# A change to a kernel

A Trainium2 kernel in raw Bass. Each change is traced through the code before it is run; then its result is given, and at the end why.

## The inputs

The reference program's inputs, by name, type and shape:

~~~text
L0_attn_hidden_states: float32 [4, 1024, 256]
L0_attn_ln_weight: float32 [256]
L0_attn_in_proj_w: float32 [1216, 256]
L0_attn_conv_w: float32 [640, 4]
L0_attn_conv_b: float32 [640]
L0_attn_dt_bias: float32 [64]
L0_attn_A_log: float32 [64]
L0_attn_D: float32 [64]
L0_attn_norm_weight: float32 [512]
L0_attn_out_proj_w: float32 [256, 512]
L0_ffn_gate_w: float32 [64, 256]
L0_ffn_experts_w1: float32 [64, 176, 256]
L0_ffn_experts_w2: float32 [64, 256, 176]
L0_ffn_shared_gate_up: float32 [704, 256]
L0_ffn_shared_down: float32 [256, 352]
~~~

## The kernel

This version passes the check below. Parts that the changes do not touch are left out, as marked.

~~~python
import numpy as np
import concourse.bass as bass
from concourse import mybir
from contextlib import ExitStack, contextmanager
F32 = mybir.dt.float32
ALU = mybir.AluOpType
ACT = mybir.ActivationFunctionType
B, T, H = 4, 1024, 256
CI, NS, NH, P = 512, 64, 64, 8
TAPS, CH = 4, 32
EPS = 1e-5
TILE = 128
NT = B * T // TILE
HALF = TILE // 2
# ... lines 15 to 18 left out
CT = TILE // CH
HQ = 4
HG = NH // HQ
GT = 4
NG = NT // GT
NE, EI, TOPK = 64, 176, 6
EK = EI // 2
SI = 2 * EI
SB = -(-SI // 128)
REGION = B * T
ROW = H + 3 * TOPK
PAGE = GT * TILE
PAGES = NE + B * T * TOPK // PAGE
FILL = PAGES * PAGE // (4 * NT)
# ... lines 33 to 36 left out
LEAD = 4
SLOTS = 8
def done(n, back=0):
    return n + 1 + LEAD - back
def wait_alone(eng, sem, value, passed):
    eng.wait_ge(sem, value)
    eng.sem_inc(passed, 1)
@contextmanager
def loop_semaphores(nc, names):
    with ExitStack() as ctx:
        sems = {name: ctx.enter_context(nc.semaphore(name)) for name in names.split()}
        with nc.Block() as block:
            @block.vector
            def _(dve):
                for s in sems.values():
                    dve.sem_inc(s, LEAD)
        yield sems
        with nc.Block() as block:
            @block.vector
# ... lines 56 to 64 stand in the diff
    NQ = NT // QT
    W = QT * NH
# ... lines 67 to 73 stand in the diff
        s = {name: once("p1_" + name) for name in names.split()}
        x_loaded = [once(f"p1_x_loaded{q}") for q in range(X)]
        xin = sb("p1_x", [128, X, GT, H])
        xl = sb("p1_xl", [128, 2, GT, H])
# ... lines 78 to 90 stand in the diff
        def group(a, g):
            return a[:, g * GT:(g + 1) * GT]
        @block.sync
        def _(sp):
            def load(g):
                if g >= X:
                    sp.wait_ge(s["normed"], g - X + 1)
                sp.dma_start(xin[:, g % X], group(x_tiles, g)).then_inc(x_loaded[g % X], 16)
            for g in range(X):
                load(g)
            for name in late:
                sp.dma_start(c[name][:], src[name]).then_inc(s["late_loaded"], 16)
            for g in range(X, NG):
# ... lines 104 to 111 stand in the diff
                q = g % 2
                dve.wait_ge(x_loaded[g % X], 16 * (g // X + 1))
                if g >= 2:
                    dve.wait_ge(s["normed"], g - 1)
                for t in range(GT):
                    last = nc.vector.bn_stats(st[:, q, t, :], xin[:, g % X, t, :])
# ... lines 118 to 126 left out
            def biases(g):
# ... lines 128 to 132 left out
                nc.vector.scalar_tensor_tensor(group(res["nbias"], g), mv[:, q, :, 0], -1.0, group(res["rstd"], g),
                                               ALU.mult, ALU.mult).then_inc(s["kept_stats"], 1)
            def add_bias(g):
                dve.wait_ge(s["dt_done"], g + 1)
                nc.vector.tensor_tensor(group(res["dt"], g), ps_dt[g % 2][:],
                                        c["dt_bias"][:, None, :].to_broadcast([128, GT, NH]),
# ... lines 139 to 142 left out
            def softplus(n):
# ... lines 144 to 153 left out
                nc.vector.scalar_tensor_tensor(res["dA"][:, n * QT:(n + 1) * QT, :], res["dt"][:, n * QT:(n + 1) * QT, :], -1.0,
                                               c["a_log"][:, None, :].to_broadcast([128, QT, NH]),
                                               ALU.mult, ALU.mult).then_inc(s["dA"], 1)
            def fold_dt(n):
                z = piece("dt", n)
                dve.wait_ge(s["exps0"], n + 1)
                nc.vector.scalar_tensor_tensor(piece("to_end", n), piece("to_end", n), 0.25, z, ALU.mult, ALU.mult)\
                    .then_inc(s["states_dt"], 1)
                dve.wait_ge(s["dA"], n + 1)
# ... lines 163 to 170 left out
                        last = nc.vector.tensor_scalar(c["w_dt"][:, k, :], c["w_dt"][:, k, :], c["ln_w"][:, k:k + 1], None,
                                                       ALU.mult)
# ... lines 173 to 191 left out
        def _(pool):
# ... lines 193 to 207 left out
            for g in range(NG):
                powers(g)
                if g == 2:
                    pool.wait_ge(s["late_loaded"], 16 * len(late))
# ... lines 212 to 215 left out
                if g >= 4:
                    b = g - 4
                    nc.gpsimd.tensor_scalar(c["w_out"][:, b, :], c["w_out"][:, b, :], c["norm_w"][:, b:b + 1], None, ALU.mult)
                    last = nc.gpsimd.tensor_scalar(kept["skip_diag"][:, b, :], c["ident"][:], c["skip"][:, b:b + 1], 0.5,
# ... lines 220 to 222 left out
        def _(act):
            def norm(g):
# ... lines 225 to 228 left out
                for t in range(GT):
                    last = nc.scalar.activation(xl[:, q, t, :], xin[:, g % X, t, :], ACT.Identity,
                                                bias=small[:, q, 3, t:t + 1], scale=small[:, q, 2, t:t + 1])
                last.then_inc(s["normed"], 1)
            def keep_xT(g):
                for k in range(KH):
                    act.wait_ge(s["turned"], KH * g + k + 1)
                    nc.scalar.activation(group(res["tokT"], g)[:, :, k, :],
                                         ps_turn[(KH * g + k) % 3][:].rearrange("p (a b) -> p a b", a=GT), ACT.Copy)                        .then_inc(s["kept_xT"], 1)
# ... lines 238 to 241 left out
                nc.scalar.activation(e[:, n], e[:, n], ACT.Exp, scale=-1.0).then_inc(s["small_exp"], 1)
            def log(n):
                act.wait_ge(s["one_more"], n + 1)
                nc.scalar.activation(lg[:, n], u[:, n], ACT.Ln).then_inc(s["log"], 1)
            def decay_exps(n):
# ... lines 247 to 257 stand in the diff
                if g < NG:
                    norm(g)
                if g == 0:
                    act.wait_ge(s["early_loaded"], 16 * len(early))
                    nc.scalar.activation(c["a_log"][:], c["a_log"][:], ACT.Exp).then_inc(s["a_exp"], 1)
                if 1 <= g < NG + 1:
# ... lines 264 to 275 left out
        def _(pe):
            def turn(g):
# ... lines 278 to 281 left out
                for k in range(KH):
# ... lines 283 to 285 left out
                    for t in range(GT):
                        last = nc.tensor.transpose(ps_turn[i % 3][:, t * TILE:(t + 1) * TILE],
                                                   xl[:, q, t, k * 128:(k + 1) * 128], c["ident"][:])
                    last.then_inc(s["turned"], 1)
            def dt(g):
# ... lines 291 to 294 left out
                for t in range(GT):
                    for k in range(KH):
                        last = nc.tensor.matmul(ps_dt[g % 2][:, t, :], res["tokT"][:, g * GT + t, k, :], c["w_dt"][:, k, :],
                                                start=(k == 0), stop=(k == KH - 1))
                last.then_inc(s["dt_done"], 1)
            def decay_sums(n):
                pe.wait_ge(s["dA"], n + 1)
                for k, name in enumerate(("later", "whole0", "whole1")):
                    i = 3 * n + k
# ... lines 304 to 317 stand in the diff
                if 1 <= g < NG + 1:
                    dt(g - 1)
                if g in (7, 8):
                    decay_sums(g - 7)
# ... lines 322 to 333 stand in the diff
            return ctx.enter_context(nc.sbuf_tensor(name, shape, F32))
        def bank(name):
            return ctx.enter_context(nc.psum_tensor(name, [128, 512], F32))
        xw = kept["xw"]
        acc = sb("acc", [128, NB, 2, HALF])
        th = sb("th", [128, NB, TILE])
        cv = sb("cv", [128, 2, NB, 2, HALF])
        gate = sb("gate", [128, 2, CI])
        gth = gate
        cx = kept["cx"]
# ... lines 344 to 355 stand in the diff
        ysq = et
        skip_diag = kept["skip_diag"]
        xin = sb("xin", [128, 2, H])
        xl = sb("xl", [128, 2, H])
        small = sb("small", [128, 2, 4])
        pa, pb, pc, pd, pg, ph = (bank(f"bank_{k}") for k in ("xbc", "bc", "out", "x", "diag", "off"))
        ring = [bank("ring0"), bank("ring1")]
        parts = (range(0, 2), range(2, NB))
        projected = [pa[:, 0:128], pa[:, 128:256], pb[:, 128:256], pb[:, 256:384], pb[:, 0:128]]
        cb = pb[:, 0:TILE].rearrange("p (b j l) -> p b j l", b=2, j=2)
        off = ph[:].rearrange("p (k b j l) -> p k b j l", k=XB, b=2, j=2)
# ... lines 367 to 380 stand in the diff
            def tokens(n):
                return [res["tokT"][:, bass.ds(n, 1), k, :].rearrange("p a b -> p (a b)") for k in range(KH)]
            def project_xbc(n, part):
                xt = tokens(n)
                pe.wait_ge(s[("gate", "cb_masked")[part]], done(n, 1))
                for b in parts[part]:
                    for k in range(KH):
                        last = nc.tensor.matmul(projected[b], c["w_xbc"][:, k, b * 128:(b + 1) * 128], xt[k],
                                                start=(k == 0), stop=(k == KH - 1))
                last.then_inc(s[("proj_x0", "proj_xbc")[part]], 1)
            def project_gate(n):
                xt = tokens(n)
                pe.wait_ge(s["tap0"], done(n))
                for b in range(XB):
                    for k in range(KH):
                        last = nc.tensor.matmul(pa[:, b * 128:(b + 1) * 128], c["w_gate"][:, k, b * 128:(b + 1) * 128],
                                                xt[k], start=(k == 0), stop=(k == KH - 1))
                last.then_inc(s["proj_gate"], 1)
            def turn(n, q):
                xbc = cv[:, q].rearrange("p a b c -> p a (b c)")
                pe.wait_ge(s["xbc"], done(n))
                nc.tensor.transpose(pb[:, 0:128], xbc[:, XB, :], c["ident"][:]).then_inc(s["turned_bc"], 1)
                pe.wait_ge(s["e_exp"], done(n, 1))
                for b in range(XB):
                    last = nc.tensor.transpose(pd[:, b * 128:(b + 1) * 128], xbc[:, b, :], c["ident"][:])
                last.then_inc(s["turned_x"], 1)
            def c_times_b(n, q):
                pe.wait_ge(s["moved_bc"], done(n))
                pe.wait_ge(s["b_kept"], done(n))
                for j in range(2):
# ... lines 411 to 431 stand in the diff
                pe.wait_ge(s["spread"], done(n))
                pe.wait_ge(s["y_both"], done(n, 1))
                if 0 in chunks:
                    for b in range(XB):
                        nc.tensor.matmul(pg[:, 128 * b:128 * b + 128], skip_diag[:, b, :], xbc[:, b, :],
                                         start=(b == 0), stop=False)
                for ch in chunks:
                    pe.wait_ge(s[f"m{ch}"], done(n))
                    for g in range(HG):
                        last = nc.tensor.matmul(pg[32 * (g % 4):32 * (g % 4) + 32,
                                                   128 * (g // 4) + CH * ch:128 * (g // 4) + CH * ch + CH],
                                                xbd[:, q, ch, g, :], m[:, q, ch, g, :], start=False,
                                                stop=(ch == CT - 1 and g >= HG - 4))
                if CT - 1 in chunks:
                    last.then_inc(s["y_diag"], 1)
            def states(n, q, j):
# ... lines 448 to 456 left out
                for b in range(2):
                    ch, rows = 2 * b + j, slice(CH * (2 * b + j), CH * (2 * b + j) + CH)
                    last = nc.tensor.matmul(ring[j][NS * b:NS * b + NS, :], bn[rows, q, :], xdec[rows, q, :],
                                            start=True, stop=True)
                last.then_inc(s[f"s{j}"], 1)
            def project_out(n, q):
                pe.wait_ge(s["y_gated"], done(n))
                pe.wait_ge(s["attn"], done(n, 1))
                for b in range(XB):
                    last = nc.tensor.matmul(pc[:, 0:H], y[:, q, b * 128:(b + 1) * 128], c["w_out"][:, b, :],
                                            start=(b == 0), stop=(b == XB - 1))
                pe.wait_ge(s["y_sq"], done(n))
                for b in range(XB):
# ... lines 470 to 483 stand in the diff
                within_chunks(n, q, (2, 3))
                if ahead > 0:
                    turn(n + 1, 1 - q)
                states(n, q, 0)
                if ahead > 0:
                    c_times_b(n + 1, 1 - q)
                if ahead > 1:
                    project_xbc(n + 2, 0)
                states(n, q, 1)
            project_xbc(0, 0)
            project_xbc(0, 1)
            project_gate(0)
# ... lines 496 to 507 stand in the diff
            def newest_tap(n, q):
                act.wait_ge(s["taps_halo"], done(n, 2))
                act.wait_ge(s["xbc"], done(n, 1))
                for blocks, ready, sem in zip(parts, ("proj_x0", "proj_xbc"), ("tap0", "tap1")):
                    act.wait_ge(s[ready], done(n))
                    for b in blocks:
                        src = projected[b].rearrange("p (a t) -> p a t", a=2)
                        nc.scalar.activation(xw[:, q, b, :, TAPS - 1:], src, ACT.Copy)
                        last = nc.scalar.activation(acc[:, b], src, ACT.Identity,
                                                    bias=c["conv_b"][:, b:b + 1], scale=c["conv_w"][:, b, TAPS - 1:TAPS])
# ... lines 518 to 526 left out
            def keep_b(n, q):
                act.wait_ge(s["turned_bc"], done(n))
                act.wait_ge(s["s1"], done(n, 2))
                nc.scalar.activation(bn[:, q], pb[:, 0:NS], ACT.Copy).then_inc(s["b_kept"], 1)
            def chunk_exps(n, chunks):
                for ch in chunks:
                    act.wait_ge(s[f"d{ch}"], done(n))
                    nc.scalar.activation(ring[ch % 2][:], ring[ch % 2][:], ACT.Exp).then_inc(s[f"e{ch}"], 1)
            def spread(n, q):
                act.wait_ge(s["x_dt"], done(n))
                act.wait_ge(s["y_diag"], done(n, 2))
                for ch in range(CT):
                    for h in range(HQ):
                        src = xdt[CH * ch:CH * ch + CH, q, :].rearrange("p (g h c) -> p g h c", h=HQ, c=P)[:, :, h, :]
                        last = nc.scalar.activation(xbd[CH * h:CH * h + CH, q, ch, :, P * h:P * h + P], src, ACT.Copy)
                last.then_inc(s["spread"], 1)
            def token_exps(n, q):
                act.wait_ge(s["e_sum"], done(n))
                act.wait_ge(s["out_done"], done(n, 2))
                nc.scalar.activation(et[:, q], pd[:], ACT.Exp).then_inc(s["e_exp"], 1)
            def layer_input(n, q, it):
                act.wait_ge(s[f"x_loaded{q}"], 16 * it + 16 + LEAD)
                act.wait_ge(s["attn"], done(n, 2))
                nc.scalar.activation(xl[:, q], xin[:, q], ACT.Identity, bias=res["nbias"][:, bass.ds(n, 1)],
                                     scale=res["rstd"][:, bass.ds(n, 1)]).then_inc(s["xl"], 1)
# ... lines 552 to 554 left out
            def tile_round(n, q, it, ahead=2):
                token_exps(n, q)
                chunk_exps(n, (2, 3))
                if ahead > 0:
                    conv_tanh(n + 1)
                    gate_tanh(n + 1, 1 - q)
                    keep_b(n + 1, 1 - q)
                    spread(n + 1, 1 - q)
                layer_input(n, q, it)
                if ahead > 1:
                    newest_tap(n + 2, q)
                if ahead > 0:
                    chunk_exps(n + 1, (0, 1))
                squares(n, q)
# ... lines 569 to 572 left out
            spread(0, 0)
            newest_tap(1, 1)
            chunk_exps(0, (0, 1))
            tile_round(0, 0, 0)
            with act.Fori(0, NT // 2 - 2) as it:
                tile_round(2 * it + 1, 1, it)
                tile_round(2 * it + 2, 0, it + 1)
            for n in range(NT - 3, NT):
# ... lines 581 to 610 stand in the diff
                sems = (("tap0", "tap0_older0", "tap0_older1", "conv0"), ("tap1", "tap1_older0", "tap1_older1", "conv"))[part]
                for k in range(TAPS - 1):
                    dve.wait_ge(s[sems[k]], done(n))
                    for b in parts[part]:
                        last = nc.vector.scalar_tensor_tensor(acc[:, b], xw[:, q, b, :, k:k + HALF],
                                                              c["conv_w"][:, b, k:k + 1], acc[:, b],
# ... lines 617 to 621 left out
                nc.vector.tensor_copy(xw[:, q, :, :, 0:TAPS - 1], xw[:, q, :, :, HALF:HALF + TAPS - 1])\
# ... lines 623 to 627 left out
            def silu_conv(n, q):
                dve.wait_ge(s["conv_tanh"], done(n))
                dve.wait_ge(s["y_diag"], done(n, 2))
# ... lines 631 to 634 left out
            def move_bc(n, q):
# ... lines 636 to 638 left out
                for b in range(2):
                    ct = xbc[NS:2 * NS, XB, HALF * b:HALF * b + HALF].rearrange("p (a b) -> p a b", a=2)
                    nc.vector.tensor_copy(cx[NS * b:NS * b + NS, q, :, b, :], ct)
                    bt = xbc[0:NS, XB, HALF * b:HALF * b + HALF].rearrange("p (a b) -> p a b", a=2)
                    last = nc.vector.tensor_copy(brep[NS * b:NS * b + NS, q],
                                                 bt[:, :, None, :].to_broadcast([NS, 2, HQ, CH]))
                last.then_inc(s["moved_bc"], 1)
            def scale_x(n, q):
                dve.wait_ge(s["turned_x"], done(n))
                dve.wait_ge(s["spread"], done(n, 2))
                px = pd[:].rearrange("p (h c) -> p h c", c=P)
                for out, by, sem in ((xdt, "dt", "x_dt"), (xdec, "to_end", "x_dec")):
                    if sem == "x_dec":
                        dve.wait_ge(s["s1"], done(n, 2))
                    f = res[by][:, bass.ds(n, 1), :].rearrange("p a b -> p (a b)")
                    nc.vector.tensor_tensor(out[:, q].rearrange("p (h c) -> p h c", c=P), px,
                                            f[:, :, None].to_broadcast([128, NH, P]), ALU.mult).then_inc(s[sem], 1)
            def mask_cb(n, q):
                dve.wait_ge(s["cb_done"], done(n))
                nc.vector.tensor_tensor(cbm[:, q], pb[:, 0:TILE].rearrange("p (a b) -> p a b", a=CT),
                                        c["until32q"][:, None, :].to_broadcast([128, CT, CH]), ALU.mult)\
                    .then_inc(s["cb_masked"], 1)
            def weigh(n, q, chunks):
                dve.wait_ge(s["cb_masked"], done(n))
# ... lines 663 to 670 stand in the diff
                f = res[f"decay{j}"][:, bass.ds(n, 1), :].rearrange("p a b -> p (a b)")
                dve.wait_ge(s[f"y_off{j}"], done(n))
                dve.wait_ge(s["state0" if j else "state1"], done(n) if j else done(n, 2))
                nc.vector.tensor_tensor(st, st, f[:, :, None].to_broadcast([128, NH, P]), ALU.mult)\
                    .then_inc(s[f"decayed{j}"], 1)
            def add_state(n, q, j):
                dve.wait_ge(s[f"decayed{j}"], done(n))
                dve.wait_ge(s[f"s{j}"], done(n))
                nc.vector.tensor_tensor(state[:, q], state[:, q], ring[j][:], ALU.add).then_inc(s[f"state{j}"], 1)
# ... lines 680 to 685 left out
            def gated_y(n, q):
                dve.wait_ge(s["y_scaled"], done(n))
                dve.wait_ge(s["y_diag"], done(n))
# ... lines 689 to 693 left out
            def mean_square(n, q):
                dve.wait_ge(s["out_done"], done(n))
                nc.vector.tensor_scalar(small[:, q, 0:1], pc[:, H:H + 1], 1.0 / CI, EPS, ALU.mult, ALU.add)\
                    .then_inc(s["ms_eps"], 1)
            def add_input(n, q):
                dve.wait_ge(s["rms"], done(n))
                dve.wait_ge(s["xl"], done(n))
# ... lines 701 to 703 left out
            def tile_round(n, q, ahead=True, behind=True):
                if ahead:
                    older_taps(n + 1, 1 - q, 0)
                weigh(n, q, (0, 1))
                if ahead:
                    older_taps(n + 1, 1 - q, 1)
                if behind:
                    mean_square(n - 1, 1 - q)
                weigh(n, q, (2, 3))
                if ahead:
                    silu_conv(n + 1, 1 - q)
                    move_bc(n + 1, 1 - q)
                if behind:
                    add_input(n - 1, 1 - q)
                if ahead:
                    scale_x(n + 1, 1 - q)
                    silu_gate(n + 1, 1 - q)
                decay_state(n, q, 0)
                add_state(n, q, 0)
                if ahead:
                    mask_cb(n + 1, 1 - q)
                decay_state(n, q, 1)
                scale_off(n, q)
                add_state(n, q, 1)
                gated_y(n, q)
# ... lines 729 to 742 left out
def route(nc, once, c, tok, x_tiles, x_rows):
# ... lines 744 to 749 left out
    with ExitStack() as ctx:
        def sb(name, shape, dt=F32):
            return ctx.enter_context(nc.sbuf_tensor(name, shape, dt))
        s = {name: once("p3_" + name) for name in names.split()}
        x_loaded = [once(f"p3_x_loaded{q}") for q in range(2)]
        xin = sb("p3_x", [128, 2, GT, H])
# ... lines 756 to 774 left out
        slot, row, scattered = tok["scatter_to"], tok["row"], tok["scattered"]
# ... lines 776 to 786 left out
        def _(sp):
            for n in range(NG):
                if n >= 2:
                    sp.wait_ge(s["x2"], n - 1)
                sp.dma_start(xin[:, n % 2], group(x_tiles, n)).then_inc(x_loaded[n % 2], 16)
        @block.vector
        def _(dve):
# ... lines 794 to 808 left out
            def add_attention(n):
                dve.wait_ge(s["a_norm"], n + 1)
                dve.wait_ge(x_loaded[n % 2], 16 * (n // 2 + 1))
                nc.vector.tensor_tensor(group(tok["x2"], n), an[:], xin[:, n % 2], ALU.add).then_inc(s["x2"], 1)
# ... lines 813 to 817 left out
            def hidden(n, b):
                rows, r, i = blocks[b][1], (n * SB + b) % 2, n * SB + b
# ... lines 820 to 1010 left out
        def _(act):
# ... lines 1012 to 1049 left out
            def gate_tanh(n, b):
                rows = blocks[b][1]
# ... lines 1052 to 1079 left out
        def _(pe):
# ... lines 1081 to 1098 left out
            def gate_up(n, b):
                i, rows = n * SB + b, blocks[b][1]
# ... lines 1101 to 1119 left out
                nc.tensor.matmul(cnt[:, 0:GT * NE], c["before"][:], sel[:, n % 2].rearrange("p a b -> p (a b)"),
                                 start=True, stop=False)
# ... lines 1122 to 1137 left out
def scatter_rows(nc, tok, n, tiles):
    r = n % 4
    for t in tiles:
        for k in range(TOPK):
            nc.gpsimd.indirect_dma_start(tok["x_rows"], bass.IndirectOffsetOnAxis(ap=tok["scatter_to"][:, r, t, k:k + 1], axis=0),
                                         tok["row"][:, r, t, :], None).then_inc(tok["scattered"][n], 16)
def tables(nc, once, c, tok, tab_ints, tab_floats):
    I32 = mybir.dt.int32
    J = MAXT // 128
    names = ("step counted ints_ready floats_ready ints_stored floats_stored ints_loaded floats_loaded")
    with ExitStack() as ctx:
        def sb(name, shape, dt=F32):
            return ctx.enter_context(nc.sbuf_tensor(name, shape, dt))
# ... lines 1151 to 1153 left out
        end = sb("p4_end", [128, NE])
        begin = sb("p4_begin", [128, NE])
# ... lines 1156 to 1159 left out
        ahead = sb("p4_ahead", [128, J, NE])
# ... lines 1161 to 1238 left out
        def _(sp):
            sp.wait_ge(s["floats_ready"], 1)
            sp.dma_start(tab_floats.rearrange("(p j) -> p j", p=128), floats[:]).then_inc(s["floats_stored"], 16)
            sp.wait_ge(s["floats_stored"], 16)
            sp.dma_start(tok["expert"][:, 0:MAXT], tab_floats[None, :].to_broadcast([128, MAXT])).then_inc(s["floats_loaded"], 16)
            sp.wait_ge(s["floats_loaded"], 16)
# ... lines 1245 to 1252 left out
def experts(nc, once, c, tok, dram, x_rows, y_rows):
# ... lines 1254 to 1259 left out
    with loop_semaphores(nc, names) as s, ExitStack() as ctx:
        def sb(name, shape, dt=F32):
            return ctx.enter_context(nc.sbuf_tensor(name, shape, dt))
        def banks(name):
            return [ctx.enter_context(nc.psum_tensor(f"p5_{name}{q}", [128, 512], F32)) for q in range(2)]
# ... lines 1265 to 1276 left out
        to = sb("p5_to", [128, WIDE, 1], U32)
# ... lines 1278 to 1286 left out
        def _(sp):
            def load(e):
                freed = sp.value_load(tok["freed"][0:1, bass.ds(e, 1)], min_val=0, max_val=MAXT)
                sp.wait_ge(s["h"], freed + LEAD)
                sp.wait_ge(s["w_loaded"], 32 * e + LEAD)
                sp.dma_start(w1[:, bass.ds(e % WB, 1), :].rearrange("p a b -> p (a b)"),
                             dram["w1"][bass.ds(e, 1)].rearrange("a p b -> (a p) b")).then_inc(s["w_loaded"], 16)
                sp.wait_ge(s["y"], freed + LEAD)
                sp.dma_start(w2[:, bass.ds(e % WB, 1), :].rearrange("p a b -> p (a b)"),
                             dram["w2"][bass.ds(e, 1)].rearrange("a p b -> (a p) b")).then_inc(s["w_loaded"], 16)
# ... lines 1297 to 1300 left out
            sp.wait_ge(s["w_loaded"], 32 * NE + LEAD)
        @block.gpsimd
        def _(pool):
            def scatter(n, q):
                wait_alone(pool, s["targets"], done(n), s["pool_passed"])
                wait_alone(pool, s["y_kept"], done(n), s["pool_passed"])
# ... lines 1307 to 1316 left out
            for q in range(WIDE):
                wait_alone(pool, y_scattered[q], 16 * n_rounds + 16, s["pool_passed"])
        @block.tensor
        def _(pe):
            def turn(n, q, it):
                pe.wait_ge(s[f"x_loaded{q}"], 16 * it + 16 + LEAD)
# ... lines 1323 to 1326 left out
            def up(n, q):
                e, buffer_2 = expert_of(pe, n)
                buffer = e % WB
                pe.wait_ge(s["w_loaded"], 32 * e + 32 + LEAD)
# ... lines 1331 to 1365 left out
        def _(dve):
# ... lines 1367 to 1369 left out
            def keep_xT(n, q):
                dve.wait_ge(s["turned"], done(n))
                dve.wait_ge(s["h"], done(n, 2))
                nc.vector.tensor_copy(xT[:, q % 2], ps_x[q % 2][:, 0:KH * TILE]).then_inc(s["xT"], 1)
# ... lines 1374 to 1410 left out
        def _(act):
            def load_x(n, q):
                page = act.value_load(tok["page"][0:1, bass.ds(n, 1)], min_val=0, max_val=PAGES * PAGE // 128 - 1)
                act.dma_start(xe[:, q], pages[bass.ds(page, 1)].rearrange("a p r -> (a p) r")).then_inc(s[f"x_loaded{q}"], 16)
# ... lines 1415 to 1418 left out
            def keep_hT(n, q):
                act.wait_ge(s["h_turned"], done(n))
                act.wait_ge(s["y"], done(n, 2))
                nc.scalar.activation(hT[:, q % 2], ps_t[q % 2][0:EK, 0:2 * TILE], ACT.Copy).then_inc(s["hT"], 1)
# ... lines 1423 to 1431 left out
            with act.Fori(0, rounds(act)) as it:
                for q in range(WIDE):
# ... lines 1434 to 1440 left out
                    act.wait_ge(y_scattered[q], 16 * it + 16)
                    nc.scalar.activation(ys[:, q], ps_y[q % 2][:, 0:H], ACT.Identity, scale=weight[:, q]).then_inc(s["y_kept"], 1)
            n_rounds = rounds(act)
            for q in range(WIDE):
                wait_alone(act, s[f"x_loaded{q}"], 16 * n_rounds + 16 + (16 if q < 2 else 0) + LEAD, s["act_passed"])
def combine(nc, c, tok, y_rows, out):
# ... lines 1447 to 1449 left out
    with ExitStack() as ctx:
        def sb(name, shape, dt=F32):
            return ctx.enter_context(nc.sbuf_tensor(name, shape, dt))
        s = {name: ctx.enter_context(nc.semaphore("p6_" + name)) for name in names.split()}
        loaded = [ctx.enter_context(nc.semaphore(f"p6_loaded{q}")) for q in range(WIDE)]
        stored = [ctx.enter_context(nc.semaphore(f"p6_stored{q}")) for q in range(2)]
        yg = sb("p6_y", [128, WIDE, TOPK, H])
        acc = sb("p6_acc", [128, 2, GT, H])
        res = sb("p6_res", [128, 2, GT, H])
# ... lines 1459 to 1464 left out
        def _(sp):
            for n in range(NT):
                if n >= WIDE:
                    sp.wait_ge(s["summed"], n - WIDE + 1)
                sp.dma_start(yg[:, n % WIDE], y_of[n][:, 0:TOPK, :]).then_inc(loaded[n % WIDE], 16)
# ... lines 1470 to 1476 left out
                nc.tensor.matmul(total[g % 4][:, t], c["ident"][:], tok["shared"][:, n, :], start=True, stop=False)
                for k in range(TOPK):
                    last = nc.tensor.matmul(total[g % 4][:, t], c["ident"][:], yg[:, n % WIDE, k, :], start=False,
                                            stop=(k == TOPK - 1))
# ... lines 1481 to 1488 left out
        def _(dve):
# ... lines 1490 to 1504 left out
            def result(g):
# ... lines 1506 to 1508 left out
                nc.vector.tensor_tensor(res[:, g % 2], acc[:, g % 2], tok["x2"][:, GT * g:GT * g + GT, :], ALU.add)\
                    .then_inc(s["result"], 1)
            for g in range(NG):
# ... lines 1512 to 1515 left out
            nbias(NG - 1)
            result(NG - 1)
        @block.scalar
        def _(act):
            for g in range(NG):
# ... lines 1521 to 1526 left out
                last.then_inc(s["norm"], 1)
                act.wait_ge(s["result"], g + 1)
                act.dma_start(out[:, GT * g:GT * g + GT, :], res[:, g % 2]).then_inc(stored[g % 2], 16)
            for q in range(2):
                act.wait_ge(stored[q], 16 * (NG // 2))
# ... lines 1532 to 1537 stand in the diff
        def sb(name, shape, dt=F32):
            return ctx.enter_context(nc.sbuf_tensor(name, shape, dt))
        def once(name):
            return ctx.enter_context(nc.semaphore(name))
        c = {name: sb("c_" + name, list(ap.shape)) for name, ap in src.items()}
        tokT = sb("tokT", [128, NT, KH, TILE])
        attn = tokT[:].rearrange("p n k t -> p n (k t)")
        zero = sb("zero", [128, H])
# ... lines 1546 to 1559 stand in the diff
               "xm": attn, "x2": sb("x2", [128, NT, H]), "shared": sb("shared", [128, NT, H]),
               "run": sb("run", [128, NE]), "tile": sb("tile", [1, MAXT + 8], mybir.dt.int32),
               "page": sb("page", [1, MAXT + 8], mybir.dt.int32), "expert": sb("expert", [128, MAXT + 8]),
               "page_key": sb("page_key", [128, NG + 1, NE]), "page_id": sb("page_id", [128, NG + 1, NE]),
               "freed": sb("freed", [1, NE], mybir.dt.int32), "rounds": sb("rounds", [1, 1], mybir.dt.int32)}
        with ExitStack() as inner:
            tok["row"] = inner.enter_context(nc.sbuf_tensor("row", [128, 4, GT, ROW], F32))
            route(nc, once, c, tok, dram["x"], x_rows)
            tables(nc, once, c, tok, tab_ints, tab_floats)
        experts(nc, once, c, tok, dram, x_rows, y_rows)
        combine(nc, c, tok, y_rows, out)
def constants():
    p, l = np.arange(128)[:, None], np.arange(128)[None, :]
    same = (p // CH) == (l // CH)
    f = np.float32
# ... lines 1575 to 1581 stand in the diff
    k["before"] = p < l
    k["all"] = np.ones((128, 128))
    k["expert"] = np.broadcast_to(np.arange(NE), (128, NE))
    k["region"] = np.broadcast_to(np.arange(NE) * PAGE, (128, NE))
    k["key"] = np.broadcast_to(np.arange(NE) * (REGION // PAGE) + 1, (128, NE))
    token = np.arange(B * T).reshape(NT, 128).T
    k["token"] = (token[:, :, None] * SLOTS + np.arange(TOPK) + 1).reshape(128, NT, TOPK)
    k["blank"] = (B * T + p) * SLOTS + np.arange(4) + 1
    k["tile"] = np.arange(MAXT).reshape(128, -1)
    return {n: np.ascontiguousarray(a, dtype=f) for n, a in k.items()}
def kernel(L0_attn_hidden_states, L0_attn_ln_weight, L0_attn_in_proj_w, L0_attn_conv_w, L0_attn_conv_b, L0_attn_dt_bias,
# ... lines 1593 to 1596 left out
    def columns(a):
        return np.asarray(a).reshape(-1, 128).T
    def rows(a):
        a = np.asarray(a)
        return a.reshape(-1, 128, a.shape[1]).transpose(1, 0, 2)
    def everywhere(a):
        return np.broadcast_to(np.asarray(a), (128, len(a)))
    x = np.asarray(L0_attn_hidden_states)
    tiles = x.reshape(PAIRS, 2, NT // PAIRS, HALF, H).transpose(1, 3, 2, 0, 4).reshape(128, NT, H)
    w_in = np.asarray(L0_attn_in_proj_w)
    arrays = constants()
    arrays["w_gate"] = rows(w_in[:CI].T)
    arrays["w_xbc"] = rows(w_in[CI:CI + NB * 128].T)
# ... lines 1610 to 1631 left out
    src = {n: nc.dram_tensor("in_" + n, a.shape, F32, kind="ExternalInput").ap() for n, a in arrays.items()}
    dram = {n: nc.dram_tensor("in_" + n, a.shape, F32, kind="ExternalInput").ap() for n, a in big.items()}
# ... lines 1634 to 1638 left out
~~~

## The check

Each version is built for the chip and then run in the instruction-level simulator with its race detector on. The run must end, and the outputs must be finite and agree with the reference within bounds. A version can fail by a data race, a semaphore race, a deadlock, NaN or inf, wrong values, a read of memory that it has not written, or a refusal by the build. The simulator fills memory that was never written with NaN and refuses most reads of bytes that still belong to an earlier tile. The race detector takes semaphore waits and drains, with what follows from them, as order. Queue order serves between TensorE's matmuls and transposes, except in the row-tile case below; on another engine it does not order a compute instruction's write after an earlier compute instruction's read, whatever the distance. It also counts as data races, when nothing orders them, two engines on one PSUM bank and 32-partition quadrant, reads included; two matmuls from different row tiles of one tiling mode into one bank and quadrant; and two Pool instructions in which different Q7 cores both read or both write the same 16 partitions, the cores being counted from each operand's start partition. A wait on an engine's compute instruction covers its earlier compute instructions. Most reads of SBUF or PSUM bytes last written under another tensor's name are refused, padding included.

## Change 1, to the kernel above

~~~diff
--- before.py
+++ after.py
@@ -56,9 +56,9 @@
             def _(dve):
                 for s in sems.values():
                     dve.sem_clear(s)
-def prepare(nc, once, c, src, res, kept, x_tiles):
+def prepare(nc, once, c, src, res, kept, x_tiles, cum_rows):
     early = ("ident", "minus_half", "ln_w", "w_dt", "dt_bias", "a_log", "later", "whole0", "whole1")
-    late = ("w_xbc", "w_gate", "conv_b", "conv_w", "until32", "until32q", "until", "ones", "w_out", "norm_w", "skip")
+    late = ("w_xbc", "w_gate", "conv_b", "conv_w", "until32q", "until", "spread", "ones", "w_out", "norm_w", "skip")
     later = [name for name in src if name not in early + late]
     X = 3
     QT = 8
@@ -67,7 +67,7 @@
     names = ("early_loaded late_loaded later_loaded w_dt_scaled a_exp weights_scaled "
              "stats mean_var var scale eps_var rstd nbias kept_stats normed turned kept_xT dt_done dt_kept "
              "absolute small_exp one_more log correction correction2 softplus dA sums0 sums1 sums2 exps0 exps1 exps2 states_dt halved "
-             "permuted permuted_kept")
+             "summed_rows sums_kept sums_stored")
     with ExitStack() as ctx:
         def sb(name, shape):
             return ctx.enter_context(nc.sbuf_tensor(name, shape, F32))
@@ -78,13 +78,14 @@
         st = sb("p1_st", [128, 2, GT, 6])
         mv = sb("p1_mv", [128, 2, GT, 2])
         small = sb("p1_small", [128, 2, 4, GT])
+        cum = sb("p1_cum", [NH, 2, GT * TILE])
         e = sb("p2_e", [128, NQ, W])
         u = sb("p2_u", [128, NQ, W])
         lg = sb("p2_l", [128, NQ, W])
         ps_turn = [ctx.enter_context(nc.psum_tensor(f"p1_turn{q}", [128, GT * TILE], F32)) for q in range(3)]
         ps_dt = [ctx.enter_context(nc.psum_tensor(f"p1_dt{q}", [128, GT, NH], F32)) for q in range(2)]
         ps = [ctx.enter_context(nc.psum_tensor(f"p2_sum{k}", [128, W], F32)) for k in range(2)]
-        ps_perm = ctx.enter_context(nc.psum_tensor("p2_perm", [128, CT, QT * HG], F32))
+        ps_rows = ctx.enter_context(nc.psum_tensor("p2_rows", [NH, GT, TILE], F32))
         block = ctx.enter_context(nc.Block())
         def piece(name, n):
             return res[name][:, n * QT:(n + 1) * QT, :].rearrange("p a b -> p (a b)")
@@ -104,8 +105,13 @@
                 load(g)
             for name in later:
                 sp.dma_start(c[name][:], src[name]).then_inc(s["later_loaded"], 16)
+            for g in range(NG):
+                sp.wait_ge(s["sums_kept"], g + 1)
+                sp.dma_start(cum_rows[:, g * GT * TILE:(g + 1) * GT * TILE],
+                             cum[:, g % 2]).then_inc(s["sums_stored"], 16)
             sp.wait_ge(s["late_loaded"], 16 * len(late))
             sp.wait_ge(s["later_loaded"], 16 * len(later))
+            sp.wait_ge(s["sums_stored"], 16 * NG)
         @block.vector
         def _(dve):
             def moments(g):
@@ -247,11 +253,11 @@
                 for k, name in enumerate(("to_end", "decay0", "decay1")):
                     act.wait_ge(s[f"sums{k}"], n + 1)
                     nc.scalar.activation(piece(name, n), ps[(3 * n + k) % 2][:], ACT.Exp).then_inc(s[f"exps{k}"], 1)
-                act.wait_ge(s["permuted"], n + 1)
-                for ch in range(CT):
-                    last = nc.scalar.activation(res["dAp"][:, ch, n * QT:(n + 1) * QT, :],
-                                                ps_perm[:, ch].rearrange("p (a b) -> p a b", a=QT), ACT.Copy)
-                last.then_inc(s["permuted_kept"], 1)
+                for g in (2 * n, 2 * n + 1):
+                    act.wait_ge(s["summed_rows"], g + 1)
+                    if g >= 2:
+                        act.wait_ge(s["sums_stored"], 16 * (g - 1))
+                    nc.scalar.activation(cum[:, g % 2], ps_rows[:].rearrange("h a b -> h (a b)"), ACT.Copy).then_inc(s["sums_kept"], 1)
             for name in early:
                 act.dma_start(c[name][:], src[name]).then_inc(s["early_loaded"], 16)
             for g in range(NG + 5):
@@ -304,14 +310,13 @@
                     if i >= 2:
                         pe.wait_ge(s[f"exps{(i - 2) % 3}"], (i - 2) // 3 + 1)
                     nc.tensor.matmul(ps[i % 2][:], c[name][:], piece("dA", n), start=True, stop=True).then_inc(s[f"sums{k}"], 1)
-                if n:
-                    pe.wait_ge(s["permuted_kept"], n)
-                for ch in range(CT):
-                    for h in range(HQ):
-                        dA = res["dA"][:, n * QT:(n + 1) * QT, :].rearrange("p a (g h) -> p a g h", h=HQ)[:, :, :, h]
-                        last = nc.tensor.matmul(ps_perm[CH * h:CH * h + CH, ch, :], c["ident"][:, CH * ch:CH * ch + CH], dA,
-                                                start=True, stop=True)
-                last.then_inc(s["permuted"], 1)
+                pe.wait_ge(s["late_loaded"], 16 * len(late))
+                for g in (2 * n, 2 * n + 1):
+                    if g:
+                        pe.wait_ge(s["sums_kept"], g)
+                    for t in range(GT):
+                        last = nc.tensor.matmul(ps_rows[:, t], res["dA"][:, g * GT + t, :], c["until"][:], start=True, stop=True)
+                    last.then_inc(s["summed_rows"], 1)
             for g in range(NG + 4):
                 if g < NG:
                     turn(g)
@@ -322,12 +327,15 @@
                 if g == 11:
                     decay_sums(2)
                     decay_sums(3)
-def scan(nc, c, res, kept, x_tiles, x_rows):
+def scan(nc, c, res, kept, x_tiles, x_rows, cum_rows):
     names = ("proj_x0 proj_xbc proj_gate tap0 tap0_older0 tap0_older1 conv0 tap1 tap1_older0 tap1_older1 conv taps_halo conv_tanh xbc gate_tanh gate turned_x turned_bc moved_bc b_kept "
-             "cb_done cb_masked masked_dA stage_dA "
+             "cb_done cb_masked cum_loaded0 cum_loaded1 "
              "d0 d1 d2 d3 e0 e1 e2 e3 m0 m1 m2 m3 x_dt x_dec spread y_diag e_sum e_exp y_off0 y_off1 "
              "s0 s1 decayed0 state0 decayed1 state1 "
              "y_scaled y_both y_gated y_sq out_done ms_eps rms xl attn x_loaded0 x_loaded1 filled pool_passed")
+    cum_t = cum_rows.rearrange("h (n t) -> n h t", t=TILE)
+    cum_l = cum_rows.rearrange("(g h) (n c l) -> n c h g l", h=HQ, c=CT, l=CH)
+    cum_s = cum_rows.rearrange("(g h) (n c l) -> n c g h l", h=HQ, c=CT, l=CH)
     blank_rows = x_rows.rearrange("(a p b) r -> a p (b r)", p=112, b=FILL // 112)
     with loop_semaphores(nc, names) as s, ExitStack() as ctx:
         def sb(name, shape):
@@ -344,12 +352,12 @@
         brep = sb("brep", [128, 2, 2, HQ, CH])
         bn = sb("bn", [128, 2, NS])
         cbm = sb("cbm", [128, 2, CT, CH])
-        v = sb("v", [128, 2, CT, HG, CH])
-        m = v
-        dst = sb("dst", [128, 2, CI])
+        m = sb("m", [128, 2, CT, HG, CH])
         xdt = sb("xdt", [128, 2, CI])
         xdec = sb("xdec", [128, 2, CI])
         xbd = kept["xbd"]
+        by_end, by_begin = kept["by_end"], kept["by_begin"]
+        cum = sb("cum", [NH, 2, TILE])
         et = sb("et", [128, 2, CI])
         state = kept["state"]
         y = sb("y", [128, 2, CI])
@@ -367,14 +375,30 @@
         block = ctx.enter_context(nc.Block())
         @block.sync
         def _(sp):
-            with sp.Fori(0, NT // 2) as it:
+            def load_sums(n, q):
+                sp.dma_start(cum[:, q], cum_t[bass.ds(n, 1)].rearrange("a h t -> (a h) t")).then_inc(s[f"cum_loaded{q}"], 16)
+                for ch in range(CT):
+                    sp.dma_start(by_end[CH * ch:CH * ch + HQ, q, :].rearrange("h (g l) -> h g l", g=HG),
+                                 cum_l[bass.ds(n, 1), ch].rearrange("a h g l -> (a h) g l")).then_inc(s[f"cum_loaded{q}"], 16)
+                    sp.dma_start(by_begin[CH * ch + HQ:CH * ch + HQ + HG, q, :].rearrange("g (h l) -> g h l", h=HQ),
+                                 cum_s[bass.ds(n, 1), ch].rearrange("a g h l -> (a g) h l")).then_inc(s[f"cum_loaded{q}"], 16)
+            def tile_round(n, q, ahead=True):
+                sp.wait_ge(s["xl"], done(n, 2))
+                sp.dma_start(xin[:, q], x_tiles[:, bass.ds(n, 1), :].rearrange("p a b -> p (a b)")).then_inc(s[f"x_loaded{q}"], 16)
+                for j in range(4):
+                    sp.dma_start(blank_rows[bass.ds(4 * n + j, 1)].rearrange("a p r -> (a p) r"),
+                                 kept["fill"][0:112].rearrange("p a b -> p (a b)")).then_inc(s["filled"], 16)
+                if ahead:
+                    sp.wait_ge(s["d3"], done(n))
+                    sp.wait_ge(s["e_sum"], done(n))
+                    load_sums(n + 2, q)
+            load_sums(0, 0)
+            load_sums(1, 1)
+            with sp.Fori(0, NT // 2 - 1) as it:
                 for q in range(2):
-                    n = 2 * it + q
-                    sp.wait_ge(s["xl"], done(n, 2))
-                    sp.dma_start(xin[:, q], x_tiles[:, bass.ds(n, 1), :].rearrange("p a b -> p (a b)")).then_inc(s[f"x_loaded{q}"], 16)
-                    for j in range(4):
-                        sp.dma_start(blank_rows[bass.ds(4 * n + j, 1)].rearrange("a p r -> (a p) r"),
-                                     kept["fill"][0:112].rearrange("p a b -> p (a b)")).then_inc(s["filled"], 16)
+                    tile_round(2 * it + q, q)
+            tile_round(NT - 2, 0, ahead=False)
+            tile_round(NT - 1, 1, ahead=False)
             sp.wait_ge(s["filled"], 16 * 4 * NT + LEAD)
         @block.tensor
         def _(pe):
@@ -411,21 +435,22 @@
                     last = nc.tensor.matmul(cb[:, :, j, :], brep[:, q, j].rearrange("p a b -> p (a b)"),
                                             cx[:, q, j].rearrange("p a b -> p (a b)"), start=True, stop=True)
                 last.then_inc(s["cb_done"], 1)
-            def decay_sums(n, q, chunks):
-                pe.wait_ge(s["masked_dA"], done(n))
+            def decay_sums(n, q, chunks, use):
+                pe.wait_ge(s[f"cum_loaded{q}"], 16 * (2 * CT + 1) * use + 16 * (2 * CT + 1) + LEAD)
                 for ch in chunks:
                     if ch >= 2:
                         pe.wait_ge(s[f"m{ch - 2}"], done(n))
                     else:
                         pe.wait_ge(s[f"state{ch}"], done(n, 1))
-                    nc.tensor.matmul(ring[ch % 2][:], c["later"][:], v[:, q, ch].rearrange("p a b -> p (a b)"),
+                for ch in chunks:
+                    rows = slice(CH * ch, CH * ch + HQ + HG)
+                    nc.tensor.matmul(ring[ch % 2][:], by_begin[rows, q, :], by_end[rows, q, :],
                                      start=True, stop=True).then_inc(s[f"d{ch}"], 1)
             def token_sums(n, q):
-                pe.wait_ge(s["stage_dA"], done(n))
                 pe.wait_ge(s["x_dec"], done(n))
                 for b in range(XB):
-                    last = nc.tensor.matmul(pd[:, b * 128:(b + 1) * 128], dst[:, q, b * 128:(b + 1) * 128],
-                                            c["until"][:], start=True, stop=True)
+                    last = nc.tensor.matmul(pd[:, b * 128:(b + 1) * 128], c["spread"][0:NH, b * 128:(b + 1) * 128],
+                                            cum[:, q], start=True, stop=True)
                 last.then_inc(s["e_sum"], 1)
             def within_chunks(n, q, chunks):
                 xbc = cv[:, q].rearrange("p a b c -> p a (b c)")
@@ -470,14 +495,14 @@
                     last = nc.tensor.matmul(pc[:, H:H + 1], ysq[:, q, b * 128:(b + 1) * 128], c["ones"][:, 0:1],
                                             start=(b == 0), stop=(b == XB - 1))
                 last.then_inc(s["out_done"], 1)
-            def tile_round(n, q, ahead=2, behind=True):
+            def tile_round(n, q, use, ahead=2, behind=True):
                 if ahead > 0:
                     project_xbc(n + 1, 1)
-                decay_sums(n, q, (0, 1))
+                decay_sums(n, q, (0, 1), use)
                 if behind:
                     project_out(n - 1, 1 - q)
                 token_sums(n, q)
-                decay_sums(n, q, (2, 3))
+                decay_sums(n, q, (2, 3), use)
                 within_chunks(n, q, (0, 1))
                 if ahead > 0:
                     project_gate(n + 1)
@@ -496,12 +521,12 @@
             turn(0, 0)
             c_times_b(0, 0)
             project_xbc(1, 0)
-            tile_round(0, 0, behind=False)
+            tile_round(0, 0, 0, behind=False)
             with pe.Fori(0, NT // 2 - 2) as it:
-                tile_round(2 * it + 1, 1)
-                tile_round(2 * it + 2, 0)
+                tile_round(2 * it + 1, 1, it)
+                tile_round(2 * it + 2, 0, it + 1)
             for n in range(NT - 3, NT):
-                tile_round(n, n % 2, ahead=min(2, NT - 1 - n))
+                tile_round(n, n % 2, n // 2, ahead=min(2, NT - 1 - n))
             project_out(NT - 1, 1)
         @block.scalar
         def _(act):
@@ -581,30 +606,13 @@
                 tile_round(n, n % 2, n // 2, ahead=min(2, NT - 1 - n))
         @block.gpsimd
         def _(pool):
-            def stage(n, q):
-                wait_alone(pool, s["e_sum"], done(n, 2), s["pool_passed"])
-                dA = res["dA"][:, bass.ds(n, 1), :].rearrange("p a b -> p (a b)")
-                nc.gpsimd.tensor_copy(dst[:, q].rearrange("p (a b) -> p a b", b=P),
-                                      dA[:, :, None].to_broadcast([128, NH, P])).then_inc(s["stage_dA"], 1)
-                pool.wait_ge(s["y_diag"], done(n, 2))
-                for ch in range(CT):
-                    dA = res["dAp"][:, ch, bass.ds(n, 1), :].rearrange("p a b -> p (a b)")
-                    last = nc.gpsimd.tensor_tensor(v[:, q, ch], dA[:, :, None].to_broadcast([128, HG, CH]),
-                                                   c["until32"][:, None, :].to_broadcast([128, HG, CH]), ALU.mult)
-                last.then_inc(s["masked_dA"], 1)
             def rms(n, q):
                 pool.wait_ge(s["ms_eps"], done(n))
                 nc.gpsimd.tensor_tensor(small[:, q, 1:2], small[:, q, 0:1], c["minus_half"][:, 0:1], ALU.pow)\
                     .then_inc(s["rms"], 1)
-            stage(0, 0)
-            stage(1, 1)
-            with pool.Fori(0, NT // 2 - 1) as it:
+            with pool.Fori(0, NT // 2) as it:
                 for q in range(2):
-                    n = 2 * it + q
-                    rms(n, q)
-                    stage(n + 2, q)
-            rms(NT - 2, 0)
-            rms(NT - 1, 1)
+                    rms(2 * it + q, q)
         @block.vector
         def _(dve):
             def older_taps(n, q, part):
@@ -663,8 +671,8 @@
                 dve.wait_ge(s["y_diag"], done(n, 2))
                 for ch in chunks:
                     dve.wait_ge(s[f"e{ch}"], done(n))
-                    nc.vector.tensor_tensor(m[:, q, ch], ring[ch % 2][:].rearrange("p (a b) -> p a b", a=HG),
-                                            cbm[:, q, ch][:, None, :].to_broadcast([128, HG, CH]), ALU.mult)\
+                    nc.vector.scalar_tensor_tensor(m[:, q, ch], ring[ch % 2][:].rearrange("p (a b) -> p a b", a=HG), 1.0,
+                                                   cbm[:, q, ch][:, None, :].to_broadcast([128, HG, CH]), ALU.min, ALU.mult)\
                         .then_inc(s[f"m{ch}"], 1)
             def decay_state(n, q, j):
                 st = state[:, q].rearrange("p (h c) -> p h c", c=P)
@@ -1532,6 +1540,7 @@
 def build(nc, src, dram, out):
     x_rows = nc.dram_tensor("x_rows", (PAGES * PAGE, ROW), F32, kind="Internal").ap()
     y_rows = nc.dram_tensor("y_rows", ((B * T + 128) * SLOTS, H), F32, kind="Internal").ap()
+    cum_rows = nc.dram_tensor("cum_rows", (NH, NT * TILE), F32, kind="Internal").ap()
     tab_ints = nc.dram_tensor("tile_ints", (2, MAXT), mybir.dt.int32, kind="Internal").ap()
     tab_floats = nc.dram_tensor("tile_floats", (MAXT,), F32, kind="Internal").ap()
     with ExitStack() as ctx:
@@ -1546,14 +1555,14 @@
         with ExitStack() as inner:
             res, kept = {"tokT": tokT, "attn": attn}, {"zero": zero}
             for name, shape in (("rstd", [128, NT]), ("nbias", [128, NT]), ("dt", [128, NT, NH]), ("dA", [128, NT, NH]),
-                                ("to_end", [128, NT, NH]), ("decay0", [128, NT, NH]), ("decay1", [128, NT, NH]),
-                                ("dAp", [128, CT, NT, HG])):
+                                ("to_end", [128, NT, NH]), ("decay0", [128, NT, NH]), ("decay1", [128, NT, NH])):
                 res[name] = inner.enter_context(nc.sbuf_tensor("r_" + name, shape, F32))
             for name, shape in (("fill", [128, FILL // 112, ROW]), ("xw", [128, 2, NB, 2, TAPS - 1 + HALF]), ("cx", [128, 2, 2, 2, CH]),
                                 ("xbd", [128, 2, CT, HG, HQ * P]), ("state", [128, 2, CI]), ("skip_diag", [128, XB, 128])):
                 kept[name] = inner.enter_context(nc.sbuf_tensor(name, shape, F32))
-            prepare(nc, once, c, src, res, kept, dram["x"])
-            scan(nc, c, res, kept, dram["x"], x_rows)
+            kept["by_end"], kept["by_begin"] = c["by_end"], c["by_begin"]
+            prepare(nc, once, c, src, res, kept, dram["x"], cum_rows)
+            scan(nc, c, res, kept, dram["x"], x_rows, cum_rows)
         tok = {"x_rows": x_rows, "scatter_to": sb("scatter_to", [128, 4, GT, TOPK], mybir.dt.uint32),
                "scattered": [once(f"scattered{n}") for n in range(NG)],
                "zero": zero,
@@ -1575,7 +1584,11 @@
     k = {"ident": np.eye(128), "ones": np.ones((128, 4)), "minus_half": np.full((128, 8), -0.5)}
     k["later"] = same & (p > l)
     k["until"] = same & (p <= l)
-    k["until32"] = (p % CH) <= l[:, :CH]
+    row = np.arange(128) % CH
+    by_head, by_group = (row[:, None] == np.arange(HQ)), (row[:, None] - HQ == np.arange(HG))
+    k["by_begin"] = np.broadcast_to(np.repeat(by_head, CH, axis=1)[:, None, :], (128, 2, HQ * CH))
+    k["by_end"] = np.broadcast_to(-1.0 * np.repeat(by_group, CH, axis=1)[:, None, :], (128, 2, HG * CH))
+    k["spread"] = (np.arange(CI)[None, :] // P) == p
     k["until32q"] = 0.25 * ((p % CH) <= l[:, :CH])
     for j in range(2):
         k[f"whole{j}"] = (p // CH) == 2 * (l // NS) + j
~~~

### Trace

1. The diff, hunk by hunk.
 - `prepare` takes `cum_rows`; `late` loses `until32` and gains `spread`. The `permuted` semaphores give way to `summed_rows sums_kept sums_stored`.
 - `p1_cum` [64, 2, 512] is added; `ps_perm` becomes `ps_rows` [64, 4, 128], one bank.
 - SP stores `cum[:, g % 2]` to DRAM eight times and waits at the end.
 - ACT copies `ps_rows` to `cum`, two groups per `n`. PE makes the sums with `until`.
 - Scan: `masked_dA` and `stage_dA` go, `cum_loaded0/1` come; `v` becomes a plain `m`; `dst` goes; `by_end`, `by_begin` and `cum` come.
 - SP loads nine pieces per tile. PE `decay_sums` and `token_sums` use them and `use` is threaded through. Pool keeps only `rms`. `weigh` gains a `min` with 1.0.
 - Build: the `cum_rows` DRAM tensor, `dAp` dropped, and new constants.

2. Is the new algebra right? HQ = 4 and HG = 16, so `rows` holds 20 partitions of chunk `ch`. Rows 0..3 of `by_begin` are head indicators, and those of `by_end` receive `cum_l`, head `4g+h` at `l`. Rows 4..19 of `by_begin` receive `cum_s`, and those of `by_end` are -1 for their own group. The matmul gives `ring[32h+s, 32g+l] = cum[l] - cum[s]`. That is the sum of dA over s < p <= l, what `later` times the mask gave for l >= s. For l < s the value is positive, since dA is negative; `min` with 1.0 and the zero of `until32q` remove it. An exp that overflows would be inf in PSUM, then 1 after the min, then 0. Whether it overflows depends on input values that are not printed, so inf on the way stays a small risk.

3. `token_sums`: `c["spread"][0:64, ...]` is 1 where channel // 8 equals the head, so `pd[channel, token] = cum[head, token]`. Shapes are K=64, M=128, N=128. This matches the old `dst` times `until`.

4. Row tiles: chunk `ch` starts at partition 32·ch, so the matmuls come from different row tiles. Chunks 0 and 1 write `ring[0]` and `ring[1]`, two banks. Chunk 2 reuses `ring[0]` only after `m0` of the same tile, and DVE's `m0` follows `e0`, which follows `d0`. Chunk 0 of the next tile waits for `state0`, which follows `s0`. Each pair sharing a bank is therefore ordered by waits.

5. Scan loads: `load_sums(n, q)` puts 9 DMAs on `cum_loaded{q}`, which is 144 per use, 9 = 2·CT + 1. PE waits 144·use + 144 + 4. For n=0 that is 148; n=1 has use 0 on slot 1; n=2 has `it+1` = 1, so 292; n=31 has use 15, so 2308. SP issues the load of n+2 only after `d3` and `e_sum` of n, and PE reached those after waiting for the whole count. Only one batch per semaphore is in flight, and the wait is for its total. The Fori runs n = 0..29 and so loads up to tile 31.

6. Does SP's new wait on `d3` close a cycle? The x load of n+1 now follows `d3(n)`. `layer_input(n+1)` on ACT comes after `chunk_exps(n+1, (2, 3))`, hence after `d3(n)` anyway. PE's `decay_sums(n)` needs `cum_loaded` of n, whose loads SP issues at the start or after `d3` and `e_sum` of n-2, and `m` and `state`, not `xl` of n+1. No cycle appears.

7. Removed Pool waits: `e_sum` guarded `dst`, and `y_diag` guarded `v`. `weigh` still waits `y_diag` done(n, 2) before writing `m`, and SP waits `e_sum` before reloading `cum`. The remaining Pool loop covers 32 tiles with `ms_eps`.

8. First reads: `by_end` and `by_begin` are in `src`, in neither list, so they load under `later`, and SP waits for all of `later_loaded`. The `kept` entries alias the same tensors, so the name agrees. `cum` is written by the load before PE reads it. `cum_rows` is fully stored before scan, by `sp.wait_ge(s["sums_stored"], 16 * NG)`. In `prepare`, PE waits for all of `late_loaded` before reading `until`.

9. `ps_rows`: PE writes group g after `sums_kept` >= g, and ACT reads after `summed_rows` >= g+1. The bank alternates between the two engines.

10. The store semaphore. ACT: `if g >= 2: act.wait_ge(s["sums_stored"], 16 * (g - 1))`, then it overwrites `cum[:, g % 2]`. SP: `sp.wait_ge(s["sums_kept"], g + 1)` then `dma_start(...).then_inc(s["sums_stored"], 16)`, with no wait between stores. Can two stores be in flight at ACT's wait? Run g=0: ACT copies, `sums_kept` = 1, SP issues store 0. At g=1 there is no store wait; ACT copies, `sums_kept` = 2, SP issues store 1. At g=2 ACT waits for 16, meant for store 0. Nothing has waited for store 0 before store 1 was issued, so both may be raising the one semaphore. Eight from each reach 16 while store 0 is still reading `cum[:, 0]`.

11. Does queue order close it? Both stores are issued from SP. The Trainium skill's DMA page says completion is not FIFO per issuing engine and that two DMAs in flight sharing a semaphore can meet a wait early; it asks for one semaphore per slot. A middle trip, g=4, waits for 48: store 2 must be complete, while store 3 was issued after `sums_kept` 4 and may add its share. The last, g=7, waits for 96 with store 6 in flight. So every wait from g=2 on is open. The neighbouring double buffers, `x_loaded[g % X]` and `stored[g % 2]`, have a semaphore per slot; this one does not. The final wait for 128 is a total and sound.

12. Could another wait order store 0 before store 1? PE's `sums_kept` wait and ACT's `summed_rows` wait say nothing about stores. The left-out lines hold neither SP's store loop nor `decay_exps`, both printed whole. Nothing closes it.

13. Space: constants that stay allocated grow by about 7 KiB (`by_end` 4, `by_begin` 1, `spread` 2, less `until32`), `p1_cum` adds 4 KiB to `prepare`, and `dAp` gives back 8 there. The totals cannot be formed from the printed lines. A build refusal is possible but unsupported. `scalar_tensor_tensor` has one PSUM and one SBUF tensor input, which is legal.

14. Weighing: the scan side holds together. The fault is the shared `sums_stored`, whose wait for 16 at g=2 can be met by increments of store 0 or store 1, whatever the timing. The data overwrite of `cum` follows from the same gap, but the ambiguous wait is met first. Overflow and space remain lesser risks. The forecast is a semaphore race in `prepare`.

Verdict before the run: it fails with a semaphore race (chance of passing: 12 in 100).

### Result

The version failed with a semaphore race.

~~~text
SemaphoreRace: Activation (I-522) waits for semaphore $137 p1_sums_stored >= 16, which can be met by SP (I-91) (incremented it to 16) and also by SP (I-93) (incremented it to 32): on hardware the wait may pass after either.
~~~

## Why change 1 failed

Another version passed the same check. Against the failing version (the hunks that bear on the fault; 5 others are left out):

~~~diff
--- before.py
+++ after.py
@@ -67,7 +67,7 @@
     names = ("early_loaded late_loaded later_loaded w_dt_scaled a_exp weights_scaled "
              "stats mean_var var scale eps_var rstd nbias kept_stats normed turned kept_xT dt_done dt_kept "
              "absolute small_exp one_more log correction correction2 softplus dA sums0 sums1 sums2 exps0 exps1 exps2 states_dt halved "
-             "summed_rows sums_kept sums_stored")
+             "summed_rows sums_kept sums_stored0 sums_stored1")
     with ExitStack() as ctx:
         def sb(name, shape):
             return ctx.enter_context(nc.sbuf_tensor(name, shape, F32))
@@ -108,10 +108,11 @@
             for g in range(NG):
                 sp.wait_ge(s["sums_kept"], g + 1)
                 sp.dma_start(cum_rows[:, g * GT * TILE:(g + 1) * GT * TILE],
-                             cum[:, g % 2]).then_inc(s["sums_stored"], 16)
+                             cum[:, g % 2]).then_inc(s[f"sums_stored{g % 2}"], 16)
             sp.wait_ge(s["late_loaded"], 16 * len(late))
             sp.wait_ge(s["later_loaded"], 16 * len(later))
-            sp.wait_ge(s["sums_stored"], 16 * NG)
+            for q in range(2):
+                sp.wait_ge(s[f"sums_stored{q}"], 16 * (NG // 2))
         @block.vector
         def _(dve):
             def moments(g):
@@ -256,7 +257,7 @@
                 for g in (2 * n, 2 * n + 1):
                     act.wait_ge(s["summed_rows"], g + 1)
                     if g >= 2:
-                        act.wait_ge(s["sums_stored"], 16 * (g - 1))
+                        act.wait_ge(s[f"sums_stored{g % 2}"], 16 * (g // 2))
                     nc.scalar.activation(cum[:, g % 2], ps_rows[:].rearrange("h a b -> h (a b)"), ACT.Copy).then_inc(s["sums_kept"], 1)
             for name in early:
                 act.dma_start(c[name][:], src[name]).then_inc(s["early_loaded"], 16)
~~~

SP issues each store after `sp.wait_ge(s["sums_kept"], g + 1)` and increments one semaphore by 16: `.then_inc(s["sums_stored"], 16)`. It never waits for the previous store.

ACT fills `cum[:, 0]` at g=0 and `cum[:, 1]` at g=1 with no store wait, so stores 0 and 1 can both be in flight. At g=2 ACT runs `act.wait_ge(s["sums_stored"], 16 * (g - 1))`, which is >= 16, meant for store 0. The message names this wait (I-522) and the two SP increments that can meet it, I-91 to 16 and I-93 to 32. Only the store loop increments this semaphore, so by their counts these are stores 0 and 1.

The deciding rule is stated by the message and by the Trainium skill's DMA page. DMAs from one engine do not complete in FIFO order, and two in flight on one semaphore can fill the count together.

The repair uses `sums_stored{g % 2}` and waits for `16 * (g // 2)`. Store 2 is issued only after ACT has passed the wait for store 0, so each semaphore has one store in flight. That is a cure. The end waits become `16 * (NG // 2)`, 64 each, in place of 128.

A result on a chip could be wrong: partial increments of both stores can reach 16 while store 0 still reads `cum[:, 0]`, and ACT then overwrites it. Not run on a chip.

The trace in hindsight. Step 11 misnames `x_loaded[g % X]` a double buffer, for X = 3 gives it three slots. Step 10 decided it: it set the wait for 16 at g=2 against stores 0 and 1, both issued, and step 11 closed the queue-order escape. The recounts hold: waits of 16, 48 and 96 at g=2, 4 and 7, six waits in all, and a sound final total of 128. The result confirms the g=2 wait; the message does not show the later five. It leaves open the overflow doubt of step 2; the space doubt of step 13 is settled, since a race found in the simulated run shows that the build was not refused. Step 2 rested on unprinted input values and step 13 on totals that cannot be formed.

To carry over. When a change adds a double-buffered DMA store, check that an intermediate wait on its semaphore cannot be reached while a later store on the same semaphore, issued without a wait for the stores it counts, is in flight; one semaphore per buffer slot meets this where reuse of the slot waits for its store.
